# A change to a kernel

A Trainium2 kernel in raw Bass. Each change is traced through the code before it is run; then its result is given, and at the end why.

## The inputs

From the reference program:

~~~python
kernel_name = 'mk_gnn_ffn_d2_gnn_r16_b7a4e7'
~~~

The reference program's inputs, by name, type and shape:

~~~text
x: float32 [6250, 256]
src: int32 [100000]
dst: int32 [100000]
edge_attr_64: float32 [100000, 64]
L0_gnn_W_fc: float32 [256, 256]
L0_gnn_W_e: float32 [64, 256]
L0_gnn_attn_h: float32 [8, 32]
L0_gnn_attn_e: float32 [8, 32]
L0_gnn_attn_t: float32 [8, 32]
L0_gnn_bias: float32 [8, 32]
L0_ffn_sW1: float32 [256, 256]
L0_ffn_sb1: float32 [256]
L0_ffn_sW2: float32 [256, 128]
L0_ffn_sb2: float32 [128]
L0_ffn_sW3: float32 [128, 256]
L0_ffn_sb3: float32 [256]
L0_ffn_eW1: float32 [4, 256, 128]
L0_ffn_eb1: float32 [4, 128]
L0_ffn_eW2: float32 [4, 128, 64]
L0_ffn_eb2: float32 [4, 64]
L0_ffn_eW3: float32 [4, 64, 256]
L0_ffn_eb3: float32 [4, 256]
L0_ffn_gW: float32 [256, 4]
L0_ffn_gb: float32 [4]
L1_gnn_W_src: float32 [256, 256]
L1_gnn_gamma: float32 [256]
L1_gnn_beta: float32 [256]
L1_ffn_router_w: float32 [32, 256]
L1_ffn_router_b: float32 [32]
L1_ffn_W1: float32 [32, 256, 64]
L1_ffn_b1: float32 [32, 64]
L1_ffn_W2: float32 [32, 64, 256]
L1_ffn_b2: float32 [32, 256]
~~~

## The kernel

This version passes the check below. Parts that the changes do not touch are left out, as marked.

~~~python
from contextlib import ExitStack, contextmanager
import concourse.bass as bass
from concourse import mybir
fp32 = mybir.dt.float32
bf16 = mybir.dt.bfloat16
i32 = mybir.dt.int32
u32 = mybir.dt.uint32
ALU = mybir.AluOpType
ACT = mybir.ActivationFunctionType
AX = mybir.AxisListType
P = 125
N, E, D = 6250, 100000, 256
NT = N // P
EP = 128
ES = 784
# ... lines 16 to 25 left out
RB = (N + 127) // 128
QB = 112
# ... lines 28 to 38 left out
PARTS = (slice(0, 112), slice(112, P))
SL = 3
# ... lines 41 to 43 left out
def arow(GX, GE, k, m):
    to, o = (GX, k) if k < SL else (GE, k - SL)
# ... lines 46 to 75 left out
def program(nc, x, src, dst, edge_attr, W_fc, W_e, attn_h, attn_e, attn_t, bias, sW1, sb1, sW2, sb2, sW3, sb3,
# ... lines 77 to 90 left out
    with ctx:
        def sb(stack, name, shape, dt=fp32):
            return stack.enter_context(nc.sbuf_tensor(name, shape, dt))
# ... lines 94 to 96 left out
        def sem(name):
            current[-1][1].append(current[-1][0].enter_context(nc.semaphore(name)))
            return current[-1][1][-1]
        def gather_sem(name):
            return ctx.enter_context(nc.semaphore(name))
# ... lines 102 to 114 left out
        sem.gather = lambda name, n=1: [gather_sem(f"{name}{k}") for k in range(n)]
# ... lines 116 to 119 left out
        ident = sb(ctx, "ident", [128, 128])
        iota = sb(ctx, "iota", [128, 128])
        below = sb(ctx, "below", [128, 128])
# ... lines 123 to 125 left out
        FIRSTI = sb(ctx, "FIRSTI", [128, NT], i32)
        RANKI = sb(ctx, "RANKI", [128, NT], i32)
# ... lines 128 to 133 left out
        GX = sb(ctx, "GX", [128, max(NT * D, SL * UT * (D + H0))])
        X = GX[0:P, 0:NT * D]
        xm_in, bi_in = sem.gather("xm_in", len(XPARTS)), sem.gather("bias_in")[0]
        with ExitStack() as early:
            a_in = sem.gather("arows", GS)
            CONTU = sb(early, "CONTU", [128, ES // UT * EP + 1], bf16)
            WHOLE = sb(early, "WHOLE", [128, ES // UT])
            GE = sb(early, "G3", [128, UT * (D + H0)])
            with phase():
                constants(nc, sem, ident, iota, below, ones, epsc, FIRSTI, RANKI)
                front(nc, sb, ps, sem, sems, x, src, dst, edge_attr, W_fc, attn_h, attn_t, W_e, attn_e, GX, a_in, ident,
                      iota, below, epsc, FT, ETD, STARTD, PRED, CONTD, CONTP, RANKD, MEAN, RSTD, ST, RDEG, FIRSTI, RANKI,
                      SRCT, RELT, GOES, BASEI, CONTU, WHOLE, RSUMD, GE)
            F = ffn_buffers(sb, early)
            with phase(), ExitStack() as s:
                ACC = sb(s, "ACC0", [128, KD * NR])
                attend(nc, sb, ps, sem, sems, pace, FT, PRED, CONTU, WHOLE, GX, a_in, ident, iota, SRCT, RELT, GOES, BASEI, ACC,
                       F, ffn_weights(F, sW1, sb1, sW2, sb2, sW3, sb3, eW1, eb1, eW2, eb2, eW3, eb3, gW, gb), GE,
                       (x, X, xm_in, bias, F["BI"], bi_in))
                rank_rows(nc, sb, ps, sem, sems, pace, "a", ident, None, ACC, RSUMD)
            with phase():
                gated_experts(nc, sb, ps, sem, sems, RSUMD, RANKI, XND, F, xm_in, bi_in, X, ST, MEAN, RSTD, ident, iota, epsc,
                              SORTD)
        with phase(), ExitStack() as s:
            ACC = sb(s, "ACC1", [128, KD * NR])
            sum_segments(nc, sb, ps, sem, sems, pace, "b", XND, iota, SRCT, RELT, BASEI, ACC)
            rank_rows(nc, sb, ps, sem, sems, pace, "b", ident, W_src, ACC, RSUMD)
# ... lines 161 to 167 left out
        with phase():
            put = mean_route(nc, sb, ps, sem, sems, RSUMD, RANKI, RDEG, gamma, beta, W1, W2, b2, Z, M1, M2, X, ST, MEAN, RSTD,
                             ident, iota, below, epsc, router_w, router_b, PAY, POSI, TE1, TE2, SORTD)
            expert_tiles(nc, sb, ps, sem, sems, SORTD, put, TE1, TE2, M1, b1, M2, ident, out)
def constants(nc, sem, ident, iota, below, ones, epsc, FIRSTI, RANKI):
    set0 = sem("const_set")
    with nc.Block() as block:
        @block.gpsimd
        def _(pool):
            nc.gpsimd.memset(ident[:, :], 0.0).then_inc(set0, 1)
            nc.gpsimd.memset(below[:, :], 1.0).then_inc(set0, 1)
# ... lines 179 to 182 left out
            nc.gpsimd.iota(iota[:, :], pattern=[[1, 128]], base=0, channel_multiplier=0,
                           allow_small_or_imprecise_dtypes=True)
            pool.wait_ge(set0, 2)
            nc.gpsimd.affine_select(out=ident[:, :], in_=ident[:, :], compare_op=ALU.not_equal, fill=1.0,
                                    base=0, pattern=[[-1, 128]], channel_multiplier=1)
            nc.gpsimd.affine_select(out=below[:, :], in_=below[:, :], compare_op=ALU.is_gt, fill=0.0,
                                    base=0, pattern=[[1, 128]], channel_multiplier=-1)
def norm_stats(nc, sb, sem, tag, X, ST, MEAN, RSTD, epsc, rows=False):
# ... lines 191 to 214 left out
def front(nc, sb, ps, sem, sems, x, src, dst, edge_attr, W_fc, attn_h, attn_t, W_e, attn_e, GX, a_in, ident, iota, below,
          epsc, FT, ETD, STARTD, PRED, CONTD, CONTP, RANKD, MEAN, RSTD, ST, RDEG, FIRSTI, RANKI, SRCT, RELT, GOES, BASEI,
          CONTU, WHOLE, RSUMD, GE):
    C = 16
    NCH = ES // C
    WX = D + 2 * H0
    NGR = NT // GT
# ... lines 222 to 224 left out
    NQ = ES // QB
    NPT = 7
    HF = ES // NPT
    with ExitStack() as s:
# ... lines 229 to 235 stand in the diff
        ETS = sb(s, "ETS", [128, NT * H0])
        DEG = sb(s, "DEG", [P, NT])
        V = sb(s, "V", [EP, ES * H0])
        F = sb(s, "F", [EP, ES * H0])
        DX = sb(s, "DX", [EP, ES + 2])
# ... lines 241 to 254 stand in the diff
        xn = [XNB[0:P, k * GT * D:(k + 1) * GT * D].rearrange("p (m d) -> p m d", d=D) for k in range(2)]
        xnT = [XNT[:, k * GT * KD * P:(k + 1) * GT * KD * P] for k in range(2)]
        AH, AT, TMP, WE = (eT[1][:, k * D:(k + 1) * D] for k in range(4))
        AE = eT[0][:, 0:D]
# ... lines 259 to 270 stand in the diff
        OFF = sb(s, "OFF", [EP, 1])
        TOTR = sb(s, "TOTR", [EP, 1])
# ... lines 273 to 279 stand in the diff
        pS = ps(s, "pS", [128, 512])
        pH = ps(s, "pH", [128, 512])
        pQ = ps(s, "pQ", [128, 512])
        idx_set, ld, q_in, w_in, we_in = sem("idx_set"), sem("dst_in"), sem("src_in"), sem("w_in"), sem("we_in")
        x_in = sems("x_in", NX)
# ... lines 285 to 299 stand in the diff
        cu_in = sem("cont_units_in")
        f_in, parts_ready, parts_out = sem("starts_in"), sem("parts_ready"), sem("parts_out")
        st, c0_in = sem.gather("starts")[0], sem.gather("c0_in")[0]
        ev = edge_attr[0:EF * ES, :].rearrange("(p j) d -> p (j d)", j=ES)
        el = edge_attr[EF * ES:E, :].rearrange("(o j) d -> o (j d)", o=1)
# ... lines 305 to 307 left out
        with nc.Block() as block:
            @block.sync
            def _(sp):
                dv = dst[0:EF * ES].rearrange("(p j) -> p j", j=ES)
# ... lines 312 to 321 left out
                def load(c):
                    k, j = c % ER, c * (C * DE)
                    if c >= ER:
                        sp.wait_ge(e_T[1], c - ER + 1)
                    sp.dma_start(ebuf[k][0:112, :], ev[0:112, j:j + C * DE]).then_inc(e_in[k], 16)
                    sp.dma_start(ebuf[k][112:EF, :], ev[112:EF, j:j + C * DE]).then_inc(e_in[k], 16)
                    if c * C < EL:
                        sp.dma_start(ebuf[k][EF:EP, :], el[:, j:j + C * DE]).then_inc(e_in[k], 16)
                    else:
                        sp.sem_inc(e_in[k], 16)
                def store(g):
                    sp.wait_ge(row_ready, g + 1)
                    for a in PARTS:
# ... lines 335 to 339 left out
                sp.dma_start(DXI[0:112, 1:ES + 1], dv[0:112, :]).then_inc(ld, 16)
                sp.dma_start(DXI[112:EF, 1:ES + 1], dv[112:EF, :]).then_inc(ld, 16)
                sp.dma_start(DXI[EF:EP, 1:EL + 1], dl).then_inc(ld, 16)
                sp.dma_start(DXI[1:EP, 0:1], dv[:, ES - 1:ES], allow_slow_non_contiguous=True).then_inc(ld, 16)
# ... lines 344 to 349 stand in the diff
                sp.dma_start(QI[:, 0:NB, :], src[0:NB * QB * EP].rearrange("(b q p) -> q b p", q=QB, p=EP)).then_inc(q_in, 16)
                sp.dma_start(QI[0:QL, NB, :], sv).then_inc(q_in, 16)
                sp.dma_start(QI[QL:QL + 1, NB, 0:E % EP], sl).then_inc(q_in, 16)
                load_x(1)
                for c in range(ER):
                    load(c)
# ... lines 356 to 358 left out
                sp.dma_start(RSUMD[RB * 128:RB * 128 + 1, :], V[0:1, 0:D]).then_inc(zero_in, 16)
# ... lines 360 to 376 left out
                load(n + 2)
                sp.wait_ge(cq_in, 16)
                cp = CONTP.rearrange("m (c j) -> m c j", j=EP)
                for u in range(QB // UT):
                    sp.dma_start(cp[:, u:NCH:QB // UT, :], CONTQ[u * UT:(u + 1) * UT, :, :]).then_inc(cont_out, 16)
                sp.wait_ge(rk_out, 16)
# ... lines 383 to 400 stand in the diff
                    sp.wait_ge(parts_ready, h + 1)
                    sp.dma_start(pv[:, a], V[:, a]).then_inc(parts_out, 16)
                sp.wait_ge(parts_out, 16 * NPT)
# ... lines 404 to 410 stand in the diff
                pool.wait_ge(zero_in, 32)
                pool.wait_ge(first_ready, 1)
                for i in range(NT):
                    pool.indirect_dma_start(STARTD[:, :], bass.IndirectOffsetOnAxis(ap=FIRSTI[:, i:i + 1], axis=0),
                                            ETS[:, i * H0:(i + 1) * H0], None,
                                            bounds_check=EA - 1, oob_is_err=False).then_inc(st, 16)
                for k in range(2):
                    pool.wait_ge(stored[k], 32 * ((NGR + 1 - k) // 2))
                pool.wait_ge(src_ready, 2)
                for t in range(GF * UT):
                    pool.indirect_dma_start(arow(GX, GE, t // UT, t % UT), None, FT[:, :],
# ... lines 422 to 424 left out
            def _(pe):
                def turn_edges(c):
                    pe.wait_ge(e_in[c % ER], 48 * (c // ER + 1))
                    for h in range(2):
                        if c:
                            pe.wait_ge(e_copied[h], c)
                        for m in range(C // 4):
                            q = h * (C // 4) + m
                            last = nc.tensor.transpose(pE[h][:, m * EP:(m + 1) * EP],
                                                       ebuf[c % ER][:, q * 2 * DE:(q + 1) * 2 * DE], ident[:, :])
                        last.then_inc(e_T[h], 1)
                def score(c):
                    pe.wait_ge(e_copied[1], c + 1)
                    if c:
                        pe.wait_ge(v_ready, c)
                    for m in range(C // 2):
# ... lines 441 to 452 stand in the diff
                        pe.wait_ge(xT_ready, g)
                    for n in range(GT * KD):
                        last = nc.tensor.transpose(pT[:, n * P:(n + 1) * P],
                                                   xn[g % 2][:, n // KD, n % KD * 128:(n % KD + 1) * 128], ident[0:P, 0:P])
                    last.then_inc(xn_T, 1)
                def project(g):
# ... lines 459 to 461 left out
                    for m in range(GT):
                        for c in range(KD):
                            n = m * KD + c
# ... lines 465 to 472 stand in the diff
                    last = nc.tensor.transpose(to[0:EP, o * QB:(o + 1) * QB], QF[:, b, :], ident[0:QB, 0:QB])
                    if b in (3, NQ - 1):
                        last.then_inc(q_turned, 1)
                turn(0)
                pe.wait_ge(w_ready, 1)
                pe.wait_ge(vb_ready, 1)
# ... lines 479 to 502 stand in the diff
                late = NGR + 10
                for c in range(NGR + 2, NCH):
                    turn_edges(c)
                    if c == late:
                        for b in range(NQ):
                            pe.wait_ge(rq_ready, 1)
                            if b >= 2:
                                pe.wait_ge(rq_copied, b - 1)
                            nc.tensor.transpose(pF[b % 2][:, 0:QB], RQ[:, b, :], ident[0:QB, 0:QB])
                            nc.tensor.transpose(pF[b % 2][:, 128:128 + QB], GQ[:, b, :], ident[0:QB, 0:QB]).then_inc(rq_T, 1)
                    score(c)
            @block.scalar
            def _(act):
# ... lines 516 to 522 left out
                def keep(c):
# ... lines 524 to 526 left out
                    nc.scalar.activation(V[:, c * C * H0:(c + 1) * C * H0], pS[:, 0:C * H0], ACT.Copy).then_inc(v_ready, 1)
# ... lines 528 to 531 left out
                def copy_turned(g):
                    act.wait_ge(xn_T, g + 1)
                    if g >= 2:
                        act.wait_ge(f_ready, g - 1)
                    nc.scalar.activation(xnT[g % 2][:, :], pT[:, 0:GT * KD * P], ACT.Copy).then_inc(xT_ready, 1)
                def rows(g):
                    act.wait_ge(f_ready, g + 1)
# ... lines 539 to 550 left out
                for g in range(NGR):
# ... lines 552 to 556 left out
                    if g + 3 < NGR and chunk_of(g + 3) > chunk_of(g + 2):
                        root(chunk_of(g + 3))
                copy_edges(NGR)
                for c in range(NGR, NCH):
                    if c + 1 < NCH:
                        copy_edges(c + 1)
                    keep(c)
            @block.vector
            def _(dve):
                nc.vector.memset(DXI[:, 0:1], -1)
                nc.vector.memset(DXI[:, 1:ES + 1 - EP], N)
# ... lines 568 to 588 stand in the diff
                        row_stats(nc, ST, X, i)
                    dve.drain()
                    for i in range(q * XC, (q + 1) * XC):
                        nc.vector.bn_aggr(MV[:, i, :], ST[:, i * 6:i * 6 + 6])
                    dve.drain()
                    a = slice(q * XC, (q + 1) * XC)
                    nc.vector.tensor_copy(MEAN[:, a], MV[:, a, 0]).then_inc(stats_done, 1)
                def spread(q):
                    dve.wait_ge(sd_done, q + 1)
                    a = slice(q * XC, (q + 1) * XC)
                    nc.vector.reciprocal(RSTD[:, a], SD[:, a])
                    dve.drain()
                def norm(g):
                    if g >= 2:
                        dve.wait_ge(xn_T, g - 1)
                    for m in range(GT):
# ... lines 605 to 623 stand in the diff
                        nc.vector.tensor_tensor(TMP[:, :], W[:, k, 0:D], a[:, :], ALU.mult)
                        dve.drain()
                        last = nc.vector.tensor_reduce(W[:, k, D + n * H0:D + (n + 1) * H0],
                                                       TMP[:, :].rearrange("p (h d) -> p h d", d=HD), AX.X, ALU.add)
                        dve.drain()
# ... lines 629 to 635 stand in the diff
                nc.vector.tensor_tensor(WE[:, :], WE[:, :], AE[:, :], ALU.mult)
                dve.drain()
                for k in range(2):
                    a = slice(k * DE, (k + 1) * DE)
                    last = nc.vector.tensor_reduce(VB[a, k * H0:(k + 1) * H0],
                                                   WE[a, :].rearrange("p (h d) -> p h d", d=HD), AX.X, ALU.add)
                last.then_inc(vb_ready, 1)
# ... lines 643 to 684 stand in the diff
                nc.vector.tensor_tensor_scan(RK[:, :], ONE[:, 0:1].to_broadcast([EP, ES]), RK[:, :], 0.0, ALU.mult, ALU.add)
                dve.drain()
                nc.vector.tensor_copy(TOTR[:, :], RK[:, ES - 1:ES]).then_inc(rtot, 1)
                dve.wait_ge(rpre, 1)
                nc.vector.tensor_scalar(OFF[:, :], pT[:, 0:1], 1.0, None, ALU.subtract)
# ... lines 690 to 692 left out
                for b in range(NQ):
                    nc.vector.tensor_scalar(GQ[:, b, :], RQ[:, b, :], NEXQ[:, b:b + 1], None, ALU.is_equal)
                nc.vector.tensor_copy(BASEI[:, :], BASEF[:, :])
# ... lines 696 to 699 left out
                last.then_inc(rq_ready, 1)
# ... lines 701 to 714 left out
                for h in range(NPT):
                    dve.wait_ge(v_ready, (h + 1) * (NCH // NPT))
                    a = slice(h * HF * H0, (h + 1) * HF * H0)
                    nc.vector.tensor_tensor(V[:, a], V[:, a], F[:, a], ALU.add).then_inc(parts_ready, 1)
def attend(nc, sb, ps, sem, sems, pace, FT, PRED, CONTU, WHOLE, GX, g_in, ident, iota, SRCT, RELT, GOES, BASEI, ACC,
           FFN, weights, GE, more):
    NCH = ES // UT
    HT = UT // 2
    RW = D + H0
    with ExitStack() as s:
# ... lines 725 to 763 left out
        pQ = ps(s, "apQ", [128, 512])
# ... lines 765 to 778 left out
        hot, hot_free, w_ready = sem("ahot"), sem("ahot_free"), sem("aweighted")
        fc_ready, val_ready = sems("firsts_ready", 2), sems("firsts_done", 2)
# ... lines 781 to 787 left out
        with nc.Block() as block:
            @block.gpsimd
            def _(pool):
# ... lines 791 to 795 left out
                for one, pat, base, mul in ((HSEL, [[-UT, H0]], 0, 1), (HSEL, [[UT, H0]], UT - 1, -1),
                                            (HSELT, [[1, 128]], 0, -UT), (HSELT, [[-1, 128]], UT - 1, UT)):
                    nc.gpsimd.affine_select(out=one[:, :], in_=one[:, :], compare_op=ALU.is_ge, fill=0.0,
                                            base=base, pattern=pat, channel_multiplier=mul).then_inc(sel, 1)
                    n += 1
                    pool.wait_ge(sel, n)
                for sign, base in ((1, 0), (-1, HD - 1)):
                    nc.gpsimd.affine_select(out=FSEL[:, :, :], in_=FSEL[:, :, :], compare_op=ALU.is_ge, fill=0.0, base=base,
                                            pattern=[[128 * sign, KD], [sign, 128]], channel_multiplier=-HD * sign).then_inc(sel, 1)
                    n += 1
                    pool.wait_ge(sel, n)
                nc.gpsimd.iota(BU[:, :], pattern=[[-1, UT]], base=0, channel_multiplier=1,
                               allow_small_or_imprecise_dtypes=True).then_inc(sel2, 1)
                for t in range(GF * UT, ES):
                    c, m = divmod(t, UT)
                    if t == GS * UT:
                        PADT, SEL, GW = FFN["PADT"], FFN["SEL"], FFN["GW"]
                        nc.gpsimd.memset(GW[:, :, :], 0.0).then_inc(fw_set, 1)
                        nc.gpsimd.memset(PADT[:, 0:PW - 1], 0.0)
                        nc.gpsimd.memset(PADT[:, PW - 1:PW], float(SKIP)).then_inc(fw_set, 1)
# ... lines 816 to 818 left out
                        nc.gpsimd.affine_select(out=SEL[:, :, :], in_=SEL[:, :, :], compare_op=ALU.is_ge, fill=0.0, base=0,
                                                pattern=[[128, SEL.shape[1]], [1, 128]], channel_multiplier=-EH2).then_inc(fw_pad, 1)
                        pool.wait_ge(fw_pad, 2)
                        nc.gpsimd.affine_select(out=SEL[:, :, :], in_=SEL[:, :, :], compare_op=ALU.is_ge, fill=0.0, base=EH2 - 1,
                                                pattern=[[-128, SEL.shape[1]], [-1, 128]], channel_multiplier=EH2)
# ... lines 824 to 829 left out
            def _(sp):
                pv = PRED.rearrange("(t p) h -> p t h", p=EP)
                def load(c, k, i, more=True):
                    sp.wait_ge(pre_free, c + 1)
                    sp.dma_start(PRE[k][:, :, :], pv[:, ds(c * UT, UT), :]).then_inc(pre_in[k], 16)
# ... lines 835 to 837 left out
                for to, of in weights:
                    sp.dma_start(to, of, allow_slow_non_contiguous=True).then_inc(fw_in, 16)
# ... lines 840 to 908 left out
            def _(pe):
# ... lines 910 to 912 left out
                def scores(c):
                    pe.wait_ge(e_ready, c + 1)
                    nc.tensor.transpose(pU[:, 0:EP], SC[:, :, :].rearrange("p h m -> p (h m)"),
                                        ident[0:EP, 0:EP]).then_inc(u_ready, 1)
# ... lines 917 to 920 left out
                def own_shares(c):
                    pe.wait_ge(s_ready, c + 1)
                    nc.tensor.matmul(pQ[:, 128:128 + UT], HSELT[:, :], R["be"][:, :], start=True, stop=True).then_inc(bu_ready, 1)
# ... lines 924 to 929 left out
                def attention(c):
                    pe.wait_ge(a_ready, c + 1)
                    nc.tensor.transpose(pV[0:EP, 0:128], U["a"][:, :], ident[:, :]).then_inc(at_ready, 1)
# ... lines 933 to 937 left out
                def rest(c, k, i, more):
                    steps = {0: scores, 8: ends}
                    pe.wait_ge(hot, c * 2 + 2)
                    for m in range(UT):
# ... lines 942 to 944 left out
                        if m % WB == 0:
                            pe.wait_ge(w_ready, c * WG + m // WB + 1)
# ... lines 947 to 958 left out
            def _(dve):
# ... lines 960 to 985 left out
                def onehots(c, k, h):
                    if h == 0:
                        dve.wait_ge(hot_free, c + 1)
                        nc.vector.tensor_copy(HOT[c % 2][:, :, EP], GOES[:, ds(c * UT, UT)])
                    nc.vector.tensor_tensor(HOT[c % 2][:, h * HT:(h + 1) * HT, 0:EP],
                                            pL[0:EP, 256:256 + EP].unsqueeze(1).to_broadcast([EP, HT, EP]),
                                            RELT[:, ds(c * UT + h * HT, HT)].unsqueeze(2).to_broadcast([EP, HT, EP]),
                                            ALU.is_equal).then_inc(hot, 1)
                def maxima(c):
# ... lines 995 to 1001 left out
                    nc.vector.tensor_tensor(U["less"][:, :], pU[:, 0:EP], U["top"][:, :], ALU.subtract).then_inc(v_ready, 1)
                    nc.vector.tensor_tensor_scan(U["first"][:, :], CT[:, 0:EP], CT[:, 0:EP], 1.0, ALU.mult, ALU.min)
                def sums(c):
# ... lines 1005 to 1007 left out
                    nc.vector.tensor_tensor_scan(U["tot"][:, ::-1], CT[:, 1:EP + 1][:, ::-1], U["fs"][:, ::-1], 0.0,
                                                 ALU.mult, ALU.max)
# ... lines 1010 to 1012 left out
                    nc.vector.tensor_tensor(Q[:, 0:5, :], pL[:, 400:400 + UT].unsqueeze(1).to_broadcast([128, 5, UT]),
                                            ENDS.unsqueeze(2).to_broadcast([128, 5, UT]), ALU.mult).then_inc(q_ready, 1)
# ... lines 1015 to 1039 left out
                    nc.vector.tensor_tensor(R["sb"][:, :], ends_of(GQ), XA[:, 1, :], ALU.mult)
# ... lines 1041 to 1065 left out
                def weight(c, k, n):
# ... lines 1067 to 1070 left out
                    nc.vector.tensor_tensor(v, v, pV[0:EP, 0:128].rearrange("p (h m) -> p h m", m=UT)[:, :, m:m + WB].rearrange("p h m -> p m h").unsqueeze(3)
                                            .to_broadcast([EP, WB, H0, HD]), ALU.mult).then_inc(w_ready, 1)
# ... lines 1073 to 1121 left out
def sum_segments(nc, sb, ps, sem, sems, pace, tag, TABLE, iota, SRCT, RELT, BASEI, ACC):
# ... lines 1123 to 1125 left out
    with ExitStack() as s:
# ... lines 1127 to 1131 left out
        g_in = [sem.gather(f"rows_in_{tag}{k}", K) for k in range(R)]
        hot, prod = sems(f"onehot_{tag}", 2), sems(f"prod_{tag}", K)
# ... lines 1134 to 1144 left out
        with nc.Block() as block:
# ... lines 1146 to 1155 left out
            def _(pe):
                for k in range(2):
                    pe.sem_inc(prod[last_bank(k)], 1)
                def group(r, g, k):
                    pe.wait_ge(hot[k % 2], r * 2 + k // 2 + 1)
# ... lines 1161 to 1173 left out
            def _(act):
                def group(r, g, k):
# ... lines 1176 to 1182 left out
                    nc.scalar.activation(HOT[k2][:, :, :], OFF[k2][:, :, :], ACT.Relu, bias=1.0,
                                         scale=-1.0).then_inc(hot[k2], 1)
# ... lines 1185 to 1290 left out
def gated_experts(nc, sb, ps, sem, sems, RSUMD, RANKI, XND, F, x_in, bi_in, X, ST, MEAN, RSTD, ident, iota, epsc, SORTD):
# ... lines 1292 to 1302 left out
    with ExitStack() as s:
# ... lines 1304 to 1333 left out
        l_ready, w_ready, wt_ready, wt_copied, wb_ready, ex_ready, gx_ready = (
# ... lines 1335 to 1342 left out
        def gather(pool, q):
            if q >= 2:
                pool.wait_ge(y_free, q - 1)
            for m in range(YC):
                i = q * YC + m
                pool.indirect_dma_start(Y[q % 2][:, m * D:(m + 1) * D], None, RSUMD[:, :],
                                        bass.IndirectOffsetOnAxis(ap=RANKI[:, i:i + 1], axis=0)
                                        ).then_inc(y_in[q % 2], 16)
        NGR = NT // GT
# ... lines 1352 to 1665 left out
def mean_route(nc, sb, ps, sem, sems, RSUMD, RANKI, RDEG, gamma, beta, W1, W2, b2, Z, M1, M2, X, ST, MEAN, RSTD, ident, iota,
               below, epsc, router_w, router_b, PAY, POSI, TE1, TE2, SORTD):
    K = 5
    NGR = NT // GT
    CH = 5
    ZC = Z[:, :].rearrange("p (c n) -> p c n", c=KD)
    with ExitStack() as s:
# ... lines 1673 to 1831 left out
        with nc.Block() as block:
# ... lines 1833 to 1846 left out
            def _(pool):
                nc.gpsimd.iota(IDEC[:, :], pattern=[[-1, NE]], base=NE, channel_multiplier=0,
                               allow_small_or_imprecise_dtypes=True).then_inc(id_set, 1)
# ... lines 1850 to 1853 left out
                nc.gpsimd.iota(IDF[:, :], pattern=[[1, NT]], base=0, channel_multiplier=NT,
                               allow_small_or_imprecise_dtypes=True).then_inc(id_set, 1)
# ... lines 1856 to 2052 left out
def expert_tiles(nc, sb, ps, sem, sems, SORTD, put, TE1, TE2, M1, b1, M2, ident, out):
    S = 4
    TS = 16
    RG = 16
    with ExitStack() as s:
# ... lines 2058 to 2066 left out
        pH = [ps(s, f"spH{k}", [128, 512]) for k in range(2)]
# ... lines 2068 to 2214 left out
~~~

## The check

Each version is built for the chip and then run in the instruction-level simulator with its race detector on. The run must end, and the outputs must be finite and agree with the reference within bounds. A version can fail by a data race, a semaphore race, a deadlock, NaN or inf, wrong values, a read of memory that it has not written, or a refusal by the build. The simulator fills memory that was never written with NaN and refuses most reads of bytes that still belong to an earlier tile.

## Change 1, to the kernel above

~~~diff
--- before.py
+++ after.py
@@ -229,7 +229,6 @@
         X = GX[0:P, 0:NT * D]
         W = sb(s, "Wext", [128, KD, WX])
         VB = sb(s, "VB", [128, 128])
-        ZB = sb(s, "ZB", [128, 128], bf16)
         MV = sb(s, "MVa", [P, NT, 2])
         SD = sb(s, "SDa", [P, NT])
         row = [sb(s, f"row{k}", [P, GT, D + H0]) for k in range(2)]
@@ -241,14 +240,28 @@
         DXI = sb(s, "DXI", [EP, ES + 2], i32)
         ebuf = [sb(s, f"ebuf{k}", [EP, C * DE]) for k in range(ER)]
         eT = [sb(s, f"eT{k}", [128, C // 2 * EP]) for k in range(2)]
-        HS = 4
-        FB = F[:, :].bitcast(bf16)
-        hotA = [FB[:, k * C * P:(k + 1) * C * P].rearrange("p (c a) -> p c a", a=P) for k in range(HS)]
-        hotB = [FB[:, HS * C * P + k * C * NT:HS * C * P + (k + 1) * C * NT].rearrange("p (c b) -> p c b", b=NT)
-                for k in range(HS)]
+        NV = NT + 1
+        SB = 13
+        SW = [min(SB, NV - b * SB) for b in range((NV + SB - 1) // SB)]
+        BW = 32
+        BK = E // BW // P
+        HITS = SB * P
+        NODE = F[0:P, 0:HITS]
+        OH = [F[0:P, (1 + k) * HITS:(2 + k) * HITS] for k in range(2)]
+        WORDS = F[:, HITS:HITS + NV * BW].bitcast(i32)
+        WORDF = F[0:P, HITS + NV * BW:HITS + 2 * NV * BW]
+        LT = F[0:P, 3 * HITS:3 * HITS + SB * BK]
+        DVI = F[0:P, 3 * HITS + SB * BK:3 * HITS + SB * BK + BK * BW].bitcast(i32)
+        SNI = sb(s, "SNI", [P, 1], i32)
+        SX = sb(s, "SX", [P, len(SW)])
+        SNX = sb(s, "SNX", [P, len(SW)])
+        SEG = sb(s, "SEG", [P, 128])
+        NODEV = sb(s, "NODEV", [P, NV])
+        ROWF = sb(s, "ROWF", [P, NV])
+        LESS = sb(s, "LESS", [P, NV])
+        ROWI = sb(s, "ROWI", [128, NV], i32)
         QI = sb(s, "QI", [QB, NQ, EP], i32)
         QF = sb(s, "QF", [QB, NQ, EP])
-        DA = sb(s, "DA", [EP, ES])
         DB = sb(s, "DB", [EP, ES])
         XNB = sb(s, "xn", [128, 2 * GT * D])
         XNT = sb(s, "xnT", [128, 2 * GT * KD * P])
@@ -259,12 +272,11 @@
         RK = DB
         CONT = XNT[:, 0:ES]
         GQ = XNB[0:QB, 0:NQ * EP].rearrange("q (b p) -> q b p", p=EP)
-        DT = XNB[0:NT, NQ * EP:NQ * EP + P]
         CONTQ = QI[:, :, :].bitcast(bf16)[:, :, 0:EP]
-        INC = sb(s, "INC", [P, 2, NT])
+        INC = sb(s, "INC", [P, NT])
         NEQ = sb(s, "NEQ", [P, NT])
         UN = sb(s, "UN", [P, NT])
-        TOT = sb(s, "TOT", [P, 2])
+        TOT = sb(s, "TOT", [P, 1])
         ONE = sb(s, "ONE", [EP, 1])
         CONTB = sb(s, "CONTB", [EP, ES], bf16)
         C0 = sb(s, "C0", [EP, H0])
@@ -273,7 +285,7 @@
         RQ = QF
         OFFQ = sb(s, "OFFQ", [QB, NQ])
         NEXQ = sb(s, "NEXQ", [QB, NQ])
-        BASEF = DA[0:1, :]
+        BASEF = F[0:1, 0:ES]
         pT = ps(s, "pT", [128, 512])
         pF = [ps(s, f"pF{m}", [128, 512]) for m in range(GT)]
         pE = [ps(s, f"pE{k}", [128, 512]) for k in range(2)]
@@ -285,15 +297,16 @@
         qf_ready, q_turned, src_ready = sem("src_cast"), sem("src_T"), sem("src_ready")
         ets_zero = sem("et_rows_zeroed")
         v_zero, zero_in = sem("v_zeroed"), sem("starts_zeroed")
-        w_ready, vb_ready, zb_ready = sem("w_ext_ready"), sem("vb_ready"), sem("zb_ready")
+        w_ready, vb_ready = sem("w_ext_ready"), sem("vb_ready")
         stats_done, sd_done = sem("stats_done"), sem("sd_done")
         xn_ready, xn_T, xT_ready = sem("xn_ready"), sem("xn_T"), sem("xT_ready")
         f_ready, row_ready, stored = sem("f_ready"), sem("row_ready"), sems("row_stored", 2)
         e_in, e_T, e_copied = sems("attr_in", ER), sems("attr_T", 2), sems("attr_Tcopied", 2)
         sc_ready, v_ready = sem("edge_scores"), sem("edge_scores_kept")
-        hot, hot_used, counted = sem("hot"), sem("hot_used"), sem("degrees_counted")
-        dt_ready, deg_ready, tot, pre, first_ready = (sem("degrees_copied"), sem("degrees_T"), sem("node_totals"),
-                                                      sem("node_prefix"), sem("firsts_ready"))
+        dv_in, node_set = sem("dst_segments_in"), sem("node_numbers_set")
+        oh_ready, seg_found, seg_read = sem("segment_onehots"), sem("segments_found"), sem("segments_read")
+        rows_ready, words_in = sem("dst_rows_known"), sem.gather("dst_rows_in")[0]
+        tot, pre, first_ready = sem("node_totals"), sem("node_prefix"), sem("firsts_ready")
         etd_out, cont_ready, cont_out, cq_in = sem("et_out"), sem("cont_ready"), sem("cont_out"), sem("cont_by_tile")
         rtot, rpre, rk_ready, rk_out = sem("rank_totals"), sem("rank_prefix"), sem("ranks_ready"), sem("ranks_out")
         rq_in, rq_ready, rq_T, rq_copied = sem("ranks_in"), sem("ranks_rel"), sem("ranks_T"), sem("ranks_Tcopied")
@@ -344,6 +357,10 @@
                 sp.dma_start(DXI[0:EF - 1, ES + 1:ES + 2], dv[1:EF, 0:1], allow_slow_non_contiguous=True).then_inc(ld, 16)
                 sp.dma_start(DXI[EF - 1:EF, ES + 1:ES + 2], dl[:, 0:1]).then_inc(ld, 16)
                 load_x(0)
+                ds32 = dst.rearrange("(p j) -> p j", j=BK * BW)
+                for a in PARTS:
+                    sp.dma_start(DVI[a, :], ds32[a, :]).then_inc(dv_in, 16)
+                sp.dma_start(SNI[0:P - 1, :], ds32[1:P, 0:1], allow_slow_non_contiguous=True).then_inc(dv_in, 16)
                 for k in range(2):
                     sp.dma_start(WE[k * DE:(k + 1) * DE, :], W_e[:, :]).then_inc(we_in, 16)
                 sp.dma_start(AE[:, :], attn_e.rearrange("h d -> (h d)").partition_broadcast(128)).then_inc(we_in, 16)
@@ -383,18 +400,16 @@
                 sp.dma_start(RQ[:, :, :], rq).then_inc(rq_in, 16)
                 sp.dma_start(BASEF[:, :], RANKD.rearrange("(o t p) -> o t p", o=1, p=EP)[:, :, 0],
                              allow_slow_non_contiguous=True).then_inc(rq_in, 16)
-                sp.wait_ge(dt_ready, 1)
                 sp.dma_start(NEXQ[0:QB - 1, :], rq[1:QB, :, 0], allow_slow_non_contiguous=True).then_inc(rq_in, 16)
                 sp.dma_start(NEXQ[QB - 1:QB, 0:NQ - 1], rq[0:1, 1:NQ, 0],
                              allow_slow_non_contiguous=True).then_inc(rq_in, 16)
                 sp.wait_ge(cont_out, 16 + 16 * (QB // UT))
                 sp.dma_start(CONTU[:, 0:NCH * EP], CONTP.unsqueeze(0).to_broadcast([H0, UT, NCH * EP])).then_inc(cu_in, 16)
-                for c in range(n + 3, NCH - 3):
+                for c in range(n + 3, NCH):
                     load(c)
+                sp.wait_ge(rq_ready, 1)
                 sp.wait_ge(st, 16 * NT)
                 sp.dma_start(F[:, :], STARTD.rearrange("(p j) h -> p (j h)", j=ES)).then_inc(f_in, 16)
-                for c in range(NCH - 3, NCH):
-                    load(c)
                 pv = PRED.rearrange("(p j) h -> p (j h)", j=ES)
                 for h in range(NPT):
                     a = slice(h * HF * H0, (h + 1) * HF * H0)
@@ -404,7 +419,21 @@
             @block.gpsimd
             def _(pool):
                 nc.gpsimd.memset(ETS[:, :], 0.0).then_inc(ets_zero, 1)
+                nc.gpsimd.memset(SEG[:, :], 0.0).then_inc(node_set, 1)
+                nc.gpsimd.iota(NODE.rearrange("p (i q) -> p i q", q=P), pattern=[[1, SB], [NT, P]], base=0, channel_multiplier=0,
+                               allow_small_or_imprecise_dtypes=True).then_inc(node_set, 1)
+                nc.gpsimd.iota(NODEV[:, :], pattern=[[1, NV]], base=0, channel_multiplier=NT,
+                               allow_small_or_imprecise_dtypes=True).then_inc(node_set, 1)
+                nc.gpsimd.memset(ROWI[:, :], 0).then_inc(node_set, 1)
+                pool.wait_ge(node_set, 4)
+                nc.gpsimd.iota(SEG[:, BK:BK + 1], pattern=[[0, 1]], base=0, channel_multiplier=BK,
+                               allow_small_or_imprecise_dtypes=True).then_inc(node_set, 1)
                 nc.gpsimd.memset(V[:, :], 0.0).then_inc(v_zero, 1)
+                pool.wait_ge(rows_ready, 1)
+                dw = dst.rearrange("(r k) -> r k", k=BW)
+                for i in range(NV):
+                    pool.indirect_dma_start(WORDS[:, i * BW:(i + 1) * BW], None, dw,
+                                            bass.IndirectOffsetOnAxis(ap=ROWI[:, i:i + 1], axis=0)).then_inc(words_in, 16)
                 pool.wait_ge(etd_out, 16)
                 pool.indirect_dma_start(C0[:, :], None, ETD[:, :],
                                         bass.IndirectOffsetOnAxis(ap=DXI[:, 1:2], axis=0)).then_inc(c0_in, 16)
@@ -441,12 +470,14 @@
                         last = nc.tensor.matmul(pS[:, m * 2 * H0:m * 2 * H0 + 128], eT[c % 2][:, m * EP:(m + 1) * EP], VB[:, :],
                                                 start=True, stop=True)
                     last.then_inc(sc_ready, 1)
-                def count(c):
-                    pe.wait_ge(hot, c + 1)
-                    for m in range(C):
-                        last = nc.tensor.matmul(pH[0:NT, 0:P], hotB[c % HS][:, m, :], hotA[c % HS][:, m, :],
-                                                start=False, stop=False, skip_group_check=True)
-                    last.then_inc(hot_used, 1)
+                def segments(b):
+                    pe.wait_ge(oh_ready, b + 1)
+                    if b:
+                        pe.wait_ge(seg_read, b)
+                    for i in range(SW[b]):
+                        o = i * (BK + 1)
+                        last = nc.tensor.matmul(pH[0:P, o:o + 128], OH[b % 2][:, i * P:(i + 1) * P], SEG[:, :], start=True, stop=True)
+                    last.then_inc(seg_found, 1)
                 def turn(g):
                     pe.wait_ge(xn_ready, (g + 1) * GT)
                     if g:
@@ -465,8 +496,6 @@
                             last = nc.tensor.matmul(pF[m][0:P, 0:WX], xnT[g % 2][:, n * P:(n + 1) * P], W[:, c, :],
                                                     start=(c == 0), stop=(c == KD - 1))
                     last.then_inc(f_ready, 1)
-                pe.wait_ge(zb_ready, 1)
-                nc.tensor.matmul(pH[0:NT, 0:P], ZB[:, 0:NT], ZB[:, 0:P], start=True, stop=False, skip_group_check=True)
                 pe.wait_ge(qf_ready, 1)
                 for b in range(NQ):
                     to, o = (pQ, b) if b < 4 else (pS, b - 4)
@@ -479,24 +508,17 @@
                 pe.wait_ge(src_ready, 2)
                 for g in range(NGR):
                     turn_edges(g)
-                    count(2 * g)
+                    if 1 <= g <= len(SW):
+                        segments(g - 1)
                     if g + 1 < NGR:
                         turn(g + 1)
-                    if 2 * g + 1 < NCH:
-                        count(2 * g + 1)
                     score(g)
                     project(g)
-                nc.tensor.matmul(pH[0:NT, 0:P], ZB[:, 0:NT], ZB[:, 0:P], start=False, stop=True,
-                                 skip_group_check=True).then_inc(counted, 1)
                 turn_edges(NGR)
-                pe.wait_ge(dt_ready, 1)
-                nc.tensor.transpose(pQ[0:P, 0:NT], DT[:, :], ident[0:NT, 0:NT]).then_inc(deg_ready, 1)
+                pe.wait_ge(tot, 1)
+                nc.tensor.matmul(pQ[0:P, 64:65], below[0:P, 0:P], TOT[:, :], start=True, stop=True).then_inc(pre, 1)
                 score(NGR)
                 turn_edges(NGR + 1)
-                pe.wait_ge(tot, 1)
-                for n in range(2):
-                    last = nc.tensor.matmul(pQ[0:P, 64 + n:65 + n], below[0:P, 0:P], TOT[:, n:n + 1], start=True, stop=True)
-                last.then_inc(pre, 1)
                 score(NGR + 1)
                 pe.wait_ge(rtot, 1)
                 nc.tensor.matmul(pT[:, 0:1], below[:, :], TOTR[:, :], start=True, stop=True).then_inc(rpre, 1)
@@ -568,21 +590,62 @@
                 nc.vector.memset(DXI[:, ES + 1 - EP:ES + 1], N + 1)
                 nc.vector.memset(DXI[:, ES + 1:ES + 2], -2)
                 nc.vector.memset(QI[:, NQ - 1, :], 0)
+                nc.vector.memset(SNI[:, :], 2 * N)
                 dve.drain()
                 dve.sem_inc(idx_set, 1)
                 nc.vector.memset(VB[:, :], 0.0)
-                nc.vector.memset(ZB[:, :], 0.0).then_inc(zb_ready, 1)
                 nc.vector.memset(NEXQ[:, :], -1.0)
                 nc.vector.memset(ONE[:, :], 1.0)
                 nc.vector.memset(UN[:, :], 1.0)
-                def onehots(c):
-                    if c >= HS:
-                        dve.wait_ge(hot_used, c - HS + 1)
-                    for to, a, w in ((hotA, DA, P), (hotB, DB, NT)):
-                        last = nc.vector.tensor_tensor(to[c % HS], iota[:, 0:w].unsqueeze(1).to_broadcast([EP, C, w]),
-                                                       a[:, c * C:(c + 1) * C].unsqueeze(2).to_broadcast([EP, C, w]),
-                                                       ALU.is_equal)
-                    last.then_inc(hot, 1)
+                def segment_bounds():
+                    dve.wait_ge(dv_in, 48)
+                    dve.wait_ge(node_set, 5)
+                    nc.vector.tensor_copy(SEG[:, 0:BK], DVI[:, 0:BK * BW:BW])
+                    nc.vector.tensor_copy(SX[:, 0:1], DVI[:, 0:1])
+                    nc.vector.tensor_copy(SNX[:, 0:1], SNI[:, :])
+                    dve.drain()
+                    nc.vector.memset(SX[0:1, 0:1], -1.0)
+                    dve.drain()
+                    for b in range(1, len(SW)):
+                        for v in (SX, SNX):
+                            nc.vector.tensor_scalar(v[:, b:b + 1], v[:, 0:1], float(b * SB), None, ALU.subtract)
+                    dve.drain()
+                def segment_hits(b):
+                    if b >= 2:
+                        dve.wait_ge(seg_found, b - 1)
+                    w = SW[b] * P
+                    nc.vector.tensor_scalar(OH[b % 2][:, 0:w], NODE[:, 0:w], SNX[:, b:b + 1], None, ALU.is_le)
+                    dve.drain()
+                    nc.vector.scalar_tensor_tensor(OH[b % 2][:, 0:w], NODE[:, 0:w], SX[:, b:b + 1], OH[b % 2][:, 0:w], ALU.is_gt,
+                                                   ALU.mult).then_inc(oh_ready, 1)
+                def segment_rows(b):
+                    dve.wait_ge(seg_found, b + 1)
+                    w, a = SW[b], slice(b * SB, b * SB + SW[b])
+                    v = pH[0:P, 0:w * (BK + 1)].rearrange("p (i k) -> p i k", k=BK + 1)
+                    lt = LT[:, 0:w * BK].rearrange("p (i k) -> p i k", k=BK)
+                    nc.vector.tensor_tensor(lt, v[:, :, 0:BK], NODEV[:, a].unsqueeze(2).to_broadcast([P, w, BK]), ALU.is_lt)
+                    nc.vector.tensor_copy(ROWF[:, a], v[:, :, BK]).then_inc(seg_read, 1)
+                    dve.drain()
+                    nc.vector.tensor_reduce(LESS[:, a], lt, AX.X, ALU.add)
+                    dve.drain()
+                    nc.vector.tensor_scalar(LESS[:, a], LESS[:, a], 1.0, 0.0, ALU.subtract, ALU.max)
+                    dve.drain()
+                    nc.vector.tensor_tensor(ROWF[:, a], ROWF[:, a], LESS[:, a], ALU.add)
+                    dve.drain()
+                    if b == len(SW) - 1:
+                        nc.vector.tensor_copy(ROWI[0:P, :], ROWF[:, :]).then_inc(rows_ready, 1)
+                def first_edges():
+                    dve.wait_ge(words_in, 16 * NV)
+                    nc.vector.tensor_copy(WORDF, WORDS[0:P, :])
+                    dve.drain()
+                    v = WORDF.rearrange("p (i k) -> p i k", k=BW)
+                    nc.vector.tensor_tensor(v, v, NODEV[:, :].unsqueeze(2).to_broadcast([P, NV, BW]), ALU.is_lt)
+                    dve.drain()
+                    nc.vector.tensor_reduce(LESS[:, :], v, AX.X, ALU.add)
+                    dve.drain()
+                    nc.vector.scalar_tensor_tensor(ROWF[:, :], ROWF[:, :], float(BW), LESS[:, :], ALU.mult, ALU.add)
+                    dve.drain()
+                    nc.vector.tensor_tensor(DEG[:, :], ROWF[:, 1:NV], ROWF[:, 0:NT], ALU.subtract)
                 def stats(q):
                     dve.wait_ge(x_in[q], 32)
                     for i in range(q * XC, (q + 1) * XC):
@@ -605,19 +668,7 @@
                         i = g * GT + m
                         nc.vector.tensor_scalar(xn[g % 2][:, m, :], X[:, i * D:(i + 1) * D], MEAN[:, i:i + 1],
                                                 RSTD[:, i:i + 1], ALU.subtract, ALU.mult).then_inc(xn_ready, 1)
-                dve.wait_ge(ld, 96)
-                nc.vector.tensor_copy(DX[:, :], DXI[:, :])
-                dve.drain()
-                nc.vector.tensor_scalar(DB[:, :], DX[:, 1:ES + 1], (NT - 1) / 2.0, 1.0 / NT, ALU.subtract, ALU.mult)
-                dve.drain()
-                nc.vector.tensor_scalar(DB[:, :], DB[:, :], 12582912.0, None, ALU.add)
-                dve.drain()
-                nc.vector.tensor_scalar(DA[:, :], DB[:, :], 12582912.0, None, ALU.subtract)
-                dve.drain()
-                nc.vector.scalar_tensor_tensor(DB[:, :], DA[:, :], -float(NT), DX[:, 1:ES + 1], ALU.mult, ALU.add)
-                dve.drain()
                 stats(0)
-                onehots(0)
                 dve.wait_ge(w_in, 48)
                 for n, a in enumerate((AH, AT)):
                     for k in range(KD):
@@ -629,7 +680,6 @@
                 last.then_inc(w_ready, 1)
                 spread(0)
                 norm(0)
-                onehots(1)
                 dve.wait_ge(q_in, 48)
                 nc.vector.tensor_copy(QF[:, :, :], QI[:, :, :]).then_inc(qf_ready, 1)
                 dve.wait_ge(we_in, 48)
@@ -643,42 +693,44 @@
                 for n, (of, w) in enumerate(((pQ, 4 * QB), (pS, (NQ - 4) * QB))):
                     dve.wait_ge(q_turned, n + 1)
                     nc.vector.tensor_copy(SRCT[:, n * 4 * QB:n * 4 * QB + w], of[0:EP, 0:w]).then_inc(src_ready, 1)
+                segment_bounds()
+                segment_hits(0)
                 norm(1)
                 stats(1)
+                segment_hits(1)
                 for g in range(NGR):
                     if g + 2 < NGR:
                         if chunk_of(g + 2) > chunk_of(g + 1):
                             spread(chunk_of(g + 2))
                         norm(g + 2)
-                    for c in range(2 * g + 2, min(2 * g + 4, NCH)):
-                        onehots(c)
+                    if 1 <= g <= len(SW):
+                        segment_rows(g - 1)
+                        if g + 1 < len(SW):
+                            segment_hits(g + 1)
                     if g + 3 < NGR and chunk_of(g + 3) > chunk_of(g + 2):
                         stats(chunk_of(g + 3))
-                dve.wait_ge(counted, 1)
-                nc.vector.tensor_copy(DT[:, :], pH[0:NT, 0:P]).then_inc(dt_ready, 1)
+                dve.wait_ge(ld, 96)
+                nc.vector.tensor_copy(DX[:, :], DXI[:, :])
+                dve.drain()
                 nc.vector.tensor_tensor(CONTB[:, :], DX[:, 1:ES + 1], DX[:, 0:ES], ALU.is_equal).then_inc(cont_ready, 1)
-                nc.vector.tensor_tensor(CONT[:, :], DX[:, 1:ES + 1], DX[:, 0:ES], ALU.is_equal)
-                dve.wait_ge(deg_ready, 1)
-                nc.vector.tensor_copy(DEG[:, :], pQ[0:P, 0:NT])
+                first_edges()
                 dve.drain()
                 nc.vector.tensor_scalar(NEQ[:, :], DEG[:, :], 1.0, None, ALU.min)
-                nc.vector.tensor_tensor_scan(INC[:, 0, :], UN[:, :], DEG[:, :], 0.0, ALU.mult, ALU.add)
-                dve.drain()
-                nc.vector.tensor_tensor_scan(INC[:, 1, :], UN[:, :], NEQ[:, :], 0.0, ALU.mult, ALU.add)
-                dve.drain()
-                nc.vector.tensor_copy(TOT[:, :], INC[:, :, NT - 1]).then_inc(tot, 1)
-                dve.drain()
-                nc.vector.tensor_tensor(INC[:, 0, :], INC[:, 0, :], DEG[:, :], ALU.subtract)
-                nc.vector.tensor_tensor(INC[:, 1, :], INC[:, 1, :], NEQ[:, :], ALU.subtract)
+                dve.drain()
+                nc.vector.tensor_tensor_scan(INC[:, :], UN[:, :], NEQ[:, :], 0.0, ALU.mult, ALU.add)
+                dve.drain()
+                nc.vector.tensor_copy(TOT[:, :], INC[:, NT - 1:NT]).then_inc(tot, 1)
+                dve.drain()
+                nc.vector.tensor_tensor(INC[:, :], INC[:, :], NEQ[:, :], ALU.subtract)
                 nc.vector.tensor_scalar(UN[:, :], NEQ[:, :], 1.0, -float(SKIP), ALU.subtract, ALU.mult)
                 nc.vector.tensor_scalar(RDEG[:, :], DEG[:, :], 1.0, None, ALU.max)
                 dve.drain()
+                nc.vector.tensor_tensor(FIRSTI[0:P, :], ROWF[:, 0:NT], UN[:, :], ALU.add).then_inc(first_ready, 1)
+                nc.vector.tensor_tensor(CONT[:, :], DX[:, 1:ES + 1], DX[:, 0:ES], ALU.is_equal)
                 dve.wait_ge(pre, 1)
-                nc.vector.scalar_tensor_tensor(FIRSTI[0:P, :], INC[:, 0, :], pQ[0:P, 64:65], UN[:, :], ALU.add,
-                                               ALU.add).then_inc(first_ready, 1)
-                nc.vector.scalar_tensor_tensor(INC[:, 1, :], INC[:, 1, :], pQ[0:P, 65:66], UN[:, :], ALU.add, ALU.add)
-                dve.drain()
-                nc.vector.tensor_scalar(RANKI[0:P, :], INC[:, 1, :], float(RB * 128), None, ALU.min)
+                nc.vector.scalar_tensor_tensor(INC[:, :], INC[:, :], pQ[0:P, 64:65], UN[:, :], ALU.add, ALU.add)
+                dve.drain()
+                nc.vector.tensor_scalar(RANKI[0:P, :], INC[:, :], float(RB * 128), None, ALU.min)
                 nc.vector.reciprocal(RDEG[:, :], RDEG[:, :])
                 nc.vector.tensor_scalar(RK[:, :], CONT[:, :], -1.0, 1.0, ALU.mult, ALU.add)
                 dve.drain()
~~~

### Trace

1. Hunks in order:
 - ZB is dropped.
 - Views hotA/hotB in F and buffer DA give way to NODE, OH, WORDS, WORDF, LT and DVI inside F, plus SNI, SX, SNX, SEG, NODEV, ROWF, LESS and ROWI.
 - DT is dropped; INC and TOT shrink.
 - BASEF moves to `F[0:1, 0:ES]`.
 - Semaphores zb_ready, hot, hot_used, counted, dt_ready and deg_ready go; dv_in, node_set, oh_ready, seg_found, seg_read, rows_ready and words_in come.
 - SP loads DVI and SNI, loses the dt_ready wait, and gates the F load by rq_ready.
 - Pool builds NODE, NODEV, SEG and ROWI, then issues 51 gathers.
 - PE swaps count() for segments() in pH, drops the `counted` matmul, and moves the prefix matmul.
 - DVE swaps onehots for segment work; the `ld`, DX and CONT code moves.

2. Sizes. P=125 and NT=50 give NV=51, SW=[13,13,13,12], BK=100000//32//125=25, HITS=1625. QB // UT and the 128-wide selectors fit H0=8, so F has 784*8=6272 columns. GT: the removed DT ended at column 7*128+125=1021 of XNB's 2*GT*256, so GT=2 fits, and the old `count(2 * g)` with NCH=49 gives NGR=25.

3. F layout: NODE 0:1625, OH 1625:3250 and 3250:4875, WORDS 1625:3257, WORDF 3257:4889, LT 4875:5200, DVI 5200:6000. All lie inside 6272. WORDS covers OH0 and seven columns of OH1. Can a gather overwrite a one-hot that PE still reads? Pool holds at `pool.wait_ge(rows_ready, 1)`, which DVE raises in segment_rows(3) after `dve.wait_ge(seg_found, b + 1)` = 4. That closes it. WORDF over LT is DVE against DVE, with drains between.

4. Constants. node_set: four increments, `pool.wait_ge(node_set, 4)`, then the SEG iota makes 5; DVE waits 5 before writing SEG[:, 0:25]. dv_in is two PARTS loads plus SNI, 48, as waited. SNI is set to 2*N before idx_set. The printed lines do not show SP's wait on idx_set; nothing is rested on it.

5. Segment matmuls. For i=0, 1, 12 the outputs are columns 0:128, 26:154 and 312:440 of pH, one bank. Does the overlap spoil results? Each `start=True` matmul overwrites; MATMULs run in program order, so columns 26i to 26i+25 keep matmul i's values. DVE reads after seg_found, and PE refills after `pe.wait_ge(seg_read, b)`. The increment sits on the copy, the second PSUM reader behind the is_lt read on the in-order DVE queue. OH slot reuse: segment_hits(2) waits seg_found 1, segment_hits(3) waits 2. Sound.

6. Arithmetic. With sorted dst, node v selects the segment with SX < v <= SNX. Segment 0 uses -1 and the last uses 12500. Row = 25p + max(count-1, 0); first edge = 32*row + count. For v=6250: row 3124 and count 32 give 100000. DEG is the difference of neighbours. Values are right when the order holds.

7. Deadlock. PE runs segments(0..3) at g=1..4; DVE runs segment_rows(0..3) at its g=1..4, with hits(0) and hits(1) issued before the loop. DVE's norm(3) at g=1 needs xn_T 2, which is turn(1), issued in PE's g=0. No cycle there. The late loads run to NCH before SP waits rq_ready; PE at chunk 35 also waits rq_ready, whose inputs SP issued earlier. No cycle is visible.

8. Removed waits, first `dve.wait_ge(counted, 1)`. It followed PE's last project(24), so everything DVE did later was ordered after all reads of xnT. What needs this? `CONT = XNT[:, 0:ES]`, columns 0:784. XNT is 2*2*2*125=1000 columns: xnT[0] is 0:500, xnT[1] is 500:1000. CONT therefore covers xnT[0] and 284 columns of xnT[1].

9. New place of the write: after `...then_inc(first_ready, 1)` comes `nc.vector.tensor_tensor(CONT[:, :], DX[:, 1:ES + 1], DX[:, 0:ES], ALU.is_equal)`, and only then `dve.wait_ge(pre, 1)`. The wait that would place DVE behind PE's projects comes one line too late.

10. Could an earlier DVE wait cover it? Loop trips: g=0 runs norm(2) with xn_T >= 1; a middle trip g=12 runs norm(14) with xn_T >= 13; the last norm is norm(24) at g=22, with xn_T >= 23, meaning turn(22). At g=23 and g=24 no norm or segment work runs. After the loop the waits are `ld` 96 and `words_in` 816. The latter comes from Pool, whose gathers wait only rows_ready, raised at g=4, and stand before its etd_out wait. spread's sd_done concerns row statistics. seg_found ends at 4. None implies xT_ready 24 or 25, nor f_ready 24 or 25.

11. So ACT's `nc.scalar.activation(xnT[g % 2][:, :], pT[...], ACT.Copy)` for g=24 writes XNT 0:500, and PE's project(24) reads those columns, neither ordered with DVE's CONT write. g=23 has the same trouble in 500:784. dve.drain() waits only for the Vector pipe; the Trainium skill's architecture overview says engines run in parallel and synchronise only through semaphores. The TOT increment does not help: it makes PE wait for DVE, and PE then sends `pre`, which DVE reads only after CONT. The question stays open as a race.

12. The moved `ld` wait. Pool reads `DXI[:, 1:2]` for C0 after rows_ready and etd_out. Formerly DVE's early `ld` wait stood before all row work. Now ETS can be finished with `ld` never waited. SP's etd_out issue is in lines left out, and whether it follows cont_ready there is unseen. The DMA page of the Trainium skill denies completion order per issuing engine, so this may be a second race, but it is not settled.

13. Others. BASEF over NODE: NODE's last read is segment_hits(3), far before RANKD exists. The F load waits rq_ready, after BASEI's copy in DVE order, and st, which follows first_ready and so first_edges. SBUF use falls: DA's 3136 bytes against about 1.4 KiB of new buffers.

14. Weighing: numbers and semaphore counts of the new search hold. The unordered write of CONT over xnT against ACT's write and PE's read of the last two groups rests wholly on printed lines and exists on every schedule for a detector that follows semaphores. A corrupted projection would only be its later consequence. The forecast is a data race on XNT.

Verdict before the run: it fails with a data race (chance of passing: 6 in 100).

### Result

The version failed with a data race.

~~~text
RaceCondition: Single-core race (core 0)
WRITE(xnT) without proper synchronization with prior op READ(xnT) which is PE instruction #611, but this WRITE is only synchronized with PE instructions through #578.
Prior Instruction I-1771 :  PE Matmult wait:S[row_ready]>=22 out=[dt.float32@pF0_set:[[512, 125], [1, 272]]] in=[dt.float32@Wext_set:[[544, 128], [1, 272]], dt.float32@xnT_set:[[1000, 128], [1, 125]]] start_tensor_calc=True stop_tensor_calc=False tile_size=(128, 128) tile_position=(0, 0) 
Current Instruction I-3336 : DVE TensorTensor out=[dt.float32@xnT_set:[[1000, 128], [1, 784]]] in=[dt.float32@DX_set+1:[[786, 128], [1, 784]], dt.float32@DX_set:[[786, 128], [1, 784]]] op=AluOpType.is_equal 
~~~

## Trying a fix

Steps 9 to 11 found it: I-3336 is CONT's 784-column write, PE #611 a project read of XNT, ordered only through #578. `pre` must precede the write. Step 12's DXI gap may lack an `ld` edge, so Pool's C0 gather gets that wait too.

~~~diff
--- before.py
+++ after.py
@@ -436,4 +436,5 @@
                                             bass.IndirectOffsetOnAxis(ap=ROWI[:, i:i + 1], axis=0)).then_inc(words_in, 16)
                 pool.wait_ge(etd_out, 16)
+                pool.wait_ge(ld, 96)
                 pool.indirect_dma_start(C0[:, :], None, ETD[:, :],
                                         bass.IndirectOffsetOnAxis(ap=DXI[:, 1:2], axis=0)).then_inc(c0_in, 16)
@@ -727,6 +728,6 @@
                 dve.drain()
                 nc.vector.tensor_tensor(FIRSTI[0:P, :], ROWF[:, 0:NT], UN[:, :], ALU.add).then_inc(first_ready, 1)
+                dve.wait_ge(pre, 1)
                 nc.vector.tensor_tensor(CONT[:, :], DX[:, 1:ES + 1], DX[:, 0:ES], ALU.is_equal)
-                dve.wait_ge(pre, 1)
                 nc.vector.scalar_tensor_tensor(INC[:, :], INC[:, :], pQ[0:P, 64:65], UN[:, :], ALU.add, ALU.add)
                 dve.drain()
~~~

The `pre` matmul follows project(24) in PE order, and project(24) follows ACT's last xnT copy, so the moved write is ordered behind both. `tot` is raised before it, so no cycle arises, and the existing drain still parts CONT from RK. The six DXI loads give exactly 96, which Pool can await without a cycle. The remaining risk is a hidden race over F, V or a left-out wait that leaned on the removed early ordering. Chance of passing: 80 in 100.

The patched version passed the check.

The race is gone, and moving the CONT write behind `pre` cures it; the version was not run on a chip. The move gives up writing CONT while the prefix matmul is awaited. Pool's `pool.wait_ge(ld, 96)` rested on left-out lines and was never tested alone, so it may be order that was already there. A separate buffer for CONT would also cure the race, if the space allows.

## Why change 1 failed

Engines run independently and only semaphores order them, as the Trainium skill's architecture overview states, so a write into an overlaid buffer needs a wait behind the other engine's last use of it. Before the change, `dve.wait_ge(counted, 1)` gave that, raised by a PE matmul behind project(24). Nothing holds the write back on a chip either, so projections could take CONT values in place of features; not run.

The trace in hindsight. Steps 8 to 10 decided it: the lost `counted` wait, the overlay, and xn_T 23 as the last wait on the late groups.

Step 14's "the last two groups" is an undercount. After turn(22), project(21), (22), (23) and (24) are unordered, and so are ACT's copies for 22, 23 and 24. PE then issues score(21) 8, project(21) 4, turn_edges(22) 8, turn(23) 4 and score(22) 8, together 32, so the 33rd is the first matmul of project(22): the read that the message names.

Step 10's "None implies xT_ready 24 or 25, nor f_ready 24 or 25" is true but starts too late: f_ready 22 and xT_ready 23 are not implied either.

Step 12 rested on left-out lines. The patched version adds a wait there in the same try as the CONT move, so its pass does not show whether a second race existed.

To carry over. When a change removes a cross-engine wait or moves a write above one, list the buffers overlaid on that engine's operands and count from the last remaining wait which of the other engine's instructions are still unordered.
